# A change to a kernel

A Trainium2 kernel in raw Bass. Each change is traced through the code before it is run; then its result is given, and at the end why.

## The inputs

The reference program's inputs, by name, type and shape:

~~~text
L0_attn_x: float32 [8, 256, 128]
L0_attn_Wqkv: float32 [128, 384]
L0_attn_bqkv: float32 [384]
L0_attn_Wout: float32 [128, 128]
L0_attn_bout: float32 [128]
L0_attn_omega: float32 [2, 16, 8, 32]
L0_attn_quad_nodes: float32 [2]
L0_attn_quad_weights: float32 [2]
L0_ffn_wqkv: float32 [2, 128, 1536]
L0_ffn_q_scale: float32 [2, 64]
L0_ffn_k_scale: float32 [2, 64]
L0_ffn_wo: float32 [2, 512, 128]
L0_ffn_ln_g: float32 [2, 128]
L0_ffn_ln_b: float32 [2, 128]
L0_ffn_w1: float32 [2, 128, 682]
L0_ffn_b1: float32 [2, 682]
L0_ffn_w2: float32 [2, 341, 128]
L0_ffn_b2: float32 [2, 128]
~~~

## The kernel

This version passes the check below. Parts that the changes do not touch are left out, as marked.

~~~python
from contextlib import ExitStack
import concourse.bass as bass
import numpy as np
from concourse import mybir
P = 128
F32 = mybir.dt.float32
BF16 = mybir.dt.bfloat16
ALU = mybir.AluOpType
ACT = mybir.ActivationFunctionType
AXX = mybir.AxisListType.X
BATCH, SEQ, CH = 8, 256, 128
TILES = BATCH * SEQ // P
UPS = SEQ // P
DEPTH = 2
A_HEADS, A_DIM, A_M, A_R = 16, 8, 32, 2
A_FEAT = A_R * A_M
PAIRS = A_HEADS // 2
QUAD = 32
GROUPS = A_HEADS // (P // QUAD)
HALF = P // 2
CLIP = 20.0
HEADS, DIM, WIN = 8, 64, 64
INNER = HEADS * DIM
HP = HEADS // 2
QK_SCALE = -8.0
KEYS = 2 * WIN
VCOL = DIM + 1
MASKED = 1e30
HID = CH * 4 * 2 // 3
HCH = -(-HID // P)
HLAST = HID - (HCH - 1) * P
EPS = 1e-5
def shape_constants():
# ... lines 34 to 38 left out
    power = (t - SEQ // 2) / np.float32(WIN // 2)
# ... lines 40 to 52 left out
    masks = np.stack([np.stack([first[:, swap], mask], 1), np.stack([mask[:, swap], mask], 1)], 1)
    masks = np.concatenate([masks, masks])
    s = np.arange(P)
    causal = (s[:, None] <= s[None, :]).astype(np.float32)
    owner = (s[:, None] // A_DIM == np.arange(A_HEADS)[None, :]).astype(np.float32)
# ... lines 58 to 63 left out
def build(nc, x, Wqkv, bqkv, Wout, bout, omega, nodes, weights, wqkv, q_scale, k_scale, wo, ln_g, ln_b,
          w1, b1, w2, b2, c_rot_cos, c_rot_sin, c_masks, c_ident, c_causal, c_owner, c_node, out):
    with ExitStack() as ctx:
        def sb(name, shape, dt=F32):
            return ctx.enter_context(nc.sbuf_tensor(name, shape, dt))
        def sem(name):
            return ctx.enter_context(nc.semaphore(name))
        x1 = sb("x1", [P, TILES, CH])
        xc = sb("xc", [P, TILES, CH])
        ident = sb("ident", [P, P])
        ident_bf = sb("ident_bf", [P, P], BF16)
        causal = sb("causal", [P, P])
        owner = sb("owner", [P, A_HEADS])
        node_sel = sb("node_sel", [P, A_R])
        rot_cos = sb("rot_cos", [P, UPS, 2, DIM])
        rot_sin = sb("rot_sin", [P, UPS, 2, DIM])
        masks_f = sb("masks_f", [P, 2, 2, KEYS])
        masks = sb("masks", [P, 2, 2, HP, KEYS], BF16)
        a_wqkv = sb("a_wqkv", [P, 3 * CH])
        a_bqkv = sb("a_bqkv", [P, 3 * CH])
        a_wout = sb("a_wout", [P, CH])
        a_bout = sb("a_bout", [P, CH])
        omega_rows = sb("omega_rows", [P, A_R, A_M])
        omega_pad = sb("omega_pad", [P, A_HEADS, A_FEAT])
        quad = sb("quad", [P, 2, A_R])
        quad_t = sb("quad_t", [P, 8, A_R])
        feat_sel = sb("feat_sel", [P, 2, A_R])
        feat_bias = sb("feat_bias", [P, 2])
        feat_ends = sb("feat_ends", [P, 2])
        power = sb("power", [P, 4])
        x_st6 = sb("x_st6", [P, TILES, 6])
        x_st2 = sb("x_st2", [P, TILES, 2])
        x_rstd = sb("x_rstd", [P, TILES])
        st6 = sb("st6", [P, 3, UPS, 6])
        st2 = sb("st2", [P, 3, UPS, 2])
# ... lines 99 to 104 stand in the diff
        a_sq = sb("a_sq", [P, UPS, 2 * CH])
        a_qkn = sb("a_qkn", [P, UPS, 2 * CH])
        a_qkT = sb("a_qkT", [P, 2, 2, SEQ])
        a_exp = sb("a_exp", [P, 2, 4 * SEQ])
        a_f = sb("a_f", [P, 2, 4 * SEQ])
        a_S = sb("a_S", [P, 2, 4, SEQ + P])
        a_vz = sb("a_vz", [P, 3, UPS, A_HEADS, QUAD])
        a_oT = sb("a_oT", [P, 2, GROUPS, SEQ])
        a_den = sb("a_den", [P, 2, UPS, A_HEADS])
        a_o = sb("a_o", [P, UPS, CH])
        a_oT2 = sb("a_oT2", [P, SEQ])
        a_y = sb("a_y", [P, UPS, CH])
        b_wqkv = sb("b_wqkv", [P, 3 * INNER])
        b_wo = sb("b_wo", [P, HP, CH])
# ... lines 119 to 121 left out
        hT = sb("hT", [P, 2, SEQ + 1])
# ... lines 123 to 129 left out
        b_kT = sb("b_kT", [P, HP, 2 * UPS, WIN])
        b_v = sb("b_v", [P, UPS, HEADS, VCOL])
        b_vb = sb("b_vb", [P, UPS, HEADS, VCOL])
# ... lines 133 to 138 left out
        c_w1 = sb("c_w1", [P, 2, HCH * P])
        c_w2 = sb("c_w2", [P, HCH, CH])
        c_b1 = sb("c_b1", [P, 2, HCH])
        c_b2 = sb("c_b2", [P, CH])
        c_lg = sb("c_lg", [P, 1])
        c_lb = sb("c_lb", [P, 1])
        c_x = sb("c_x", [P, UPS, CH])
        c_hn = sb("c_hn", [P, UPS, CH])
        c_hT = sb("c_hT", [P, SEQ])
        c_st6 = sb("c_st6", [P, UPS, 6])
        c_st2 = sb("c_st2", [P, UPS, 2])
        c_rstd = sb("c_rstd", [P, UPS])
        c_gelu = sb("c_gelu", [P, HCH, SEQ])
        c_act = sb("c_act", [P, HCH, SEQ])
        f_y = sb("f_y", [P, TILES, CH])
        f_st6 = sb("f_st6", [P, TILES, 6])
        f_st2 = sb("f_st2", [P, TILES, 2])
# ... lines 156 to 163 stand in the diff
        out_stored = sem("out_stored")
        a_zeroed = sem("a_zeroed")
        zeroed = sem("zeroed")
        prep_dve = sem("prep_dve")
        root_in = sem("root_in")
        root_ready = sem("root_ready")
        quad_logs_in = sem("quad_logs_in")
        quad_logs = sem("quad_logs")
        feat_bias_ready = sem("feat_bias_ready")
        feat_ends_exp = sem("feat_ends_exp")
        prep_done = sem("prep_done")
        masks_ready = sem("masks_ready")
        x_var = sem("x_var")
        x_rstd_ready = sem("x_rstd_ready")
        a_var = [sem("a_var_out"), sem("a_var_in2")]
        a_rstd = [sem("a_rstd_out"), sem("a_rstd_in2")]
        a_ss_ready = sem("a_ss_ready")
        a_rn_ready = sem("a_rn_ready")
        den_ready = sem("den_ready")
        xn_ready = sem("xn_ready")
# ... lines 184 to 189 stand in the diff
        aqkn_ready = sem("aqkn_ready")
        aqkT_ps = sem("aqkT_ps")
        aqkT_sb = sem("aqkT_sb")
        feat_ps = sem("feat_ps")
        feat_exp = sem("feat_exp")
# ... lines 195 to 208 left out
        tables_ready = sem("tables_ready")
# ... lines 210 to 251 left out
        gelu_sb = sem("gelu_sb")
        act_ready = sem("act_ready")
        xb_ready = sem("xb_ready")
        w2_ps = sem("w2_ps")
        f_var = sem("f_var")
# ... lines 257 to 268 stand in the diff
        STEPS_B = TILES
        STEPS_C = BATCH
# ... lines 271 to 276 stand in the diff
            return flat(xt(buf, b, u))
# ... lines 278 to 294 stand in the diff
                sp.dma_start(qk_scale[:, l, 0, :], q_scale[l].partition_broadcast(P)).then_inc(const_loaded, 16)
                sp.dma_start(qk_scale[:, l, 1, :], k_scale[l].partition_broadcast(P)).then_inc(const_loaded, 16)
            def attn_weights(l):
                if l:
                    sp.wait_ge(wo_ps, l * STEPS_B)
                sp.dma_start(b_wqkv[:], wqkv[l]).then_inc(attn_w_loaded, 16)
                sp.dma_start(b_wo[:], wo[l].rearrange("(k p) n -> p k n", p=P)).then_inc(attn_w_loaded, 16)
            def ffn_weights(l):
                if l:
                    sp.wait_ge(xc_ready, (l + 1) * STEPS_C)
                    sp.wait_ge(fhnT_sb, l * STEPS_C)
                    sp.wait_ge(gelu_sb, l * STEPS_C)
                    sp.wait_ge(xb_ready, l * STEPS_C)
                else:
                    sp.wait_ge(zeroed, ZEROED)
                for g in range(2):
                    sp.dma_start(c_w1[:, g, 0:HID], w1[l][:, g * HID:(g + 1) * HID]).then_inc(ffn_w_loaded, 16)
                    for c in range(HCH):
                        n = P if c < HCH - 1 else HLAST
                        at = g * HID + c * P
                        sp.dma_start(c_b1[0:n, g, c:c + 1], b1[l][at:at + n].unsqueeze(1)).then_inc(ffn_w_loaded, 16)
                sp.dma_start(c_w2[:, 0:HCH - 1, :],
                             w2[l][0:(HCH - 1) * P].rearrange("(k p) n -> p k n", p=P)).then_inc(ffn_w_loaded, 16)
                sp.dma_start(c_w2[0:HLAST, HCH - 1, :], w2[l][(HCH - 1) * P:HID]).then_inc(ffn_w_loaded, 16)
                sp.dma_start(c_b2[:], b2[l].partition_broadcast(P)).then_inc(ffn_w_loaded, 16)
                sp.dma_start(c_lg[:], ln_g[l].unsqueeze(1)).then_inc(ffn_w_loaded, 16)
                sp.dma_start(c_lb[:], ln_b[l].unsqueeze(1)).then_inc(ffn_w_loaded, 16)
            def values_beside(l, i):
                m, u = l * STEPS_B + i, i % UPS
                sp.wait_ge(v_sb, m + 1)
                if m:
                    sp.wait_ge(vb_sb, 32 * m)
                else:
                    sp.wait_ge(zeroed, B_SET)
                for here, at in ((slice(0, WIN), u), (slice(WIN, P), 1 - u)):
                    sp.dma_start(b_vb[here, u], b_v[here, at]).then_inc(vb_sb, 16)
# ... lines 331 to 337 left out
            for f in range(PARTS):
                here = slice(f * TILES // PARTS, (f + 1) * TILES // PARTS)
                sp.wait_ge(f_ready, f + 1)
                sp.dma_start(ov[:, here, :], f_y[:, here, :]).then_inc(out_stored, 16)
            sp.wait_ge(out_stored, PARTS * 16)
        @block.gpsimd
        def _(pool):
            G = nc.gpsimd
# ... lines 346 to 348 left out
            def inverse_root(out, x):
                shape = list(out.shape)
                G.tensor_tensor(x, x, power[:, 2:3].broadcast_to(shape), ALU.add)
                pool.drain()
                return G.tensor_tensor(out, x, power[:, 0:1].broadcast_to(shape), ALU.pow)
            def copied(out, x, b):
                if isinstance(b, int):
                    return G.tensor_tensor(out, x, power[:, 3:4].unsqueeze(2).broadcast_to(list(out.shape)), ALU.add)
                return G.tensor_copy(out, x)
            def inverse_norm(out, x):
                G.tensor_tensor(out, x, power[:, 0:1].broadcast_to(list(out.shape)), ALU.pow)
                pool.drain()
                return G.tensor_scalar(out, out, 1e12, None, ALU.min)
            def a_rstds(i, g):
                pool.wait_ge(a_var[i], g + 1)
                at = i * (1 + g % 2)
                inverse_root(rstd[:, at], st2[:, at, :, 1]).then_inc(a_rstd[i], 1)
# ... lines 366 to 390 stand in the diff
                    for half in range(2):
                        here = slice(half * DIM // 2, (half + 1) * DIM // 2)
# ... lines 393 to 405 stand in the diff
                    pool.wait_ge(b_ss_ready, m + 1)
                    if m:
                        pool.wait_ge(rot_ready, m)
                    inverse_norm(b_rn[:], b_ss[:]).then_inc(b_rn_ready, 1)
                    pool.drain()
# ... lines 411 to 415 left out
                def stream_out(b):
                    copied(c_x[:], xt(xc, b, 0, UPS), b).then_inc(cx_ready, 1)
                    pool.drain()
                    G.tensor_tensor(xt(xc, b, 0, UPS), c_x[:], c_b2[:].unsqueeze(1).broadcast_to([P, UPS, CH]),
                                    ALU.add).then_inc(xb_ready, 1)
                def rstds(m):
                    pool.wait_ge(c_var, m + 1)
                    inverse_root(c_rstd[:], c_st2[:, :, 1]).then_inc(c_rstd_ready, 1)
# ... lines 424 to 442 left out
            for f in range(PARTS + 1):
                if f < PARTS:
                    here = slice(f * TILES // PARTS, (f + 1) * TILES // PARTS)
                    pool.wait_ge(f_var, f + 1)
                    inverse_root(f_rstd[:, here], f_st2[:, here, 1]).then_inc(f_rstd_ready, 1)
                if f >= 1:
                    here = slice((f - 1) * TILES // PARTS, f * TILES // PARTS)
                    pool.wait_ge(f_normed, f)
                    G.tensor_tensor(f_y[:, here, :], f_y[:, here, :], x1[:, here, :], ALU.add).then_inc(f_ready, 1)
        @block.scalar
        def _(act):
            def copy(dst, src):
                return nc.scalar.activation(dst, src, ACT.Copy)
# ... lines 456 to 458 left out
            nc.scalar.activation(quad_t[:, 1], quad_t[:, 0], ACT.Ln).then_inc(quad_logs, 1)
            def a_squares(b):
                act.wait_ge(aqk_sb, (b + 1) * UPS)
                act.wait_ge(a_ss_ready, b)
                nc.scalar.activation(a_sq[:], a_qk[:, b % 2], ACT.Square).then_inc(asq_sb, 1)
            def a_qkT_out(b):
                act.wait_ge(aqkT_ps, b + 1)
                copy(a_qkT[:, b % 2], bank[0][:].rearrange("p (a t) -> p a t", a=2)).then_inc(aqkT_sb, 1)
            def a_features_exp(t):
# ... lines 468 to 470 left out
                nc.scalar.activation(a_exp[:, t % 2], wide[0][:], ACT.Exp, bias=feat_bias[:, 0:1]).then_inc(feat_exp, 1)
# ... lines 472 to 475 left out
            def a_values_out(b, half):
# ... lines 477 to 479 left out
                copy(a_oT[:, b % 2, 2 * half:2 * half + 2],
                     wide[2][:, 512:1024].rearrange("p (g t) -> p g t", t=SEQ)).then_inc(aoT_sb, 1)
            def a_turned_out(b):
                act.wait_ge(ao2_ps, b + 1)
                copy(a_oT2[:], bank[1][:, 0:SEQ]).then_inc(ao2_sb, 1)
            def a_step(g):
                for j in range(4):
                    t = 4 * g + j
                    if t + 1 < 4 * BATCH:
                        a_features_exp(t + 1)
                    if j == 0 and 0 < g <= BATCH:
                        a_values_out(g - 1, 1)
                    if j == 2 and g < BATCH:
                        a_values_out(g, 0)
                    if t < 4 * BATCH:
# ... lines 495 to 514 stand in the diff
                a_step(g)
            act.wait_ge(zeroed, B_SET)
            for l in range(DEPTH):
                def b_shifted(i):
                    b, u = i // UPS % 2, i % UPS
                    act.wait_ge(hT_ps, l * STEPS_B + i + 1)
                    at = u * P
                    copy(hT[0:64, b, at:at + P], wide[0][0:64, 0:P]).then_inc(hT_sb, 1)
                    copy(hT[64:P, b, at + 1:at + 1 + P], wide[0][64:P, 0:P]).then_inc(hT_sb, 1)
# ... lines 524 to 533 left out
                def b_values(i):
# ... lines 535 to 539 left out
                    copy(b_v[:, i % UPS, :, 0:DIM], each).then_inc(v_sb, 1)
                def b_queries(i):
                    act.wait_ge(qT_ps, l * STEPS_B + i + 1)
                    copy(b_qT[:], wide[2][:, 512:1024].rearrange("p (k t) -> p k t", t=P)).then_inc(qT_sb, 1)
# ... lines 544 to 554 left out
                def b_weights_turned(i, half):
                    act.wait_ge(pT_ps, 2 * (l * STEPS_B + i) + half + 1)
                    where = bank[1][:] if half else wide[0][:, 512:1024]
                    copy(b_pT[:, half * HP:(half + 1) * HP], where.rearrange("p (h t) -> p h t", t=P)).then_inc(pT_sb, 1)
# ... lines 559 to 617 left out
        def _(dve):
            V = nc.vector
            def mult(out, a, b):
                return V.tensor_tensor(out, a, b, ALU.mult)
            def stats(tiles, st6, st2, own=True):
                if own:
                    dve.drain()
                for i, t in enumerate(tiles):
                    V.bn_stats(st6[:, i], t)
                dve.drain()
                for i in range(len(tiles)):
                    last = V.bn_aggr(st2[:, i], st6[:, i])
                return last
            def normalised(out, t, i, st2, rstd):
                return V.tensor_scalar(out, t, st2[:, i, 0:1], rstd[:, i:i + 1], ALU.subtract, ALU.mult)
            def then(ins):
                ins.then_inc(prep_dve, 1)
# ... lines 635 to 658 stand in the diff
                dve.wait_ge(asq_sb, b + 1)
# ... lines 660 to 668 stand in the diff
                    mult(a_qkn[:, u].rearrange("p (h d) -> p h d", d=A_DIM),
                         a_qk[:, b % 2, u].rearrange("p (h d) -> p h d", d=A_DIM),
                         r.broadcast_to([P, 2 * A_HEADS, A_DIM])).then_inc(aqkn_ready, 1)
            def a_features_clip(t):
                dve.wait_ge(feat_exp, t + 1)
                V.tensor_scalar(a_f[:, t % 2], a_exp[:, t % 2], feat_ends[:, 0:1], feat_ends[:, 1:2],
                                ALU.max, ALU.min).then_inc(feat_clip, 1)
            def a_scores_diag(t):
                dve.wait_ge(aS_ps, t + 1)
                mult(a_S[:, t % 2, :, 0:SEQ].rearrange("p i (a t) -> p i a t", t=P),
                     wide[1][:].rearrange("p (i a t) -> p i a t", i=4, t=P),
                     causal[:].unsqueeze(1).unsqueeze(1).broadcast_to([P, 4, 2, P])).then_inc(aS_diag, 1)
            def a_outputs(g):
# ... lines 682 to 687 left out
                V.reciprocal(a_den[:, 1], a_den[:, 0]).then_inc(den_ready, 1)
# ... lines 689 to 695 left out
            def a_projected(g):
                dve.wait_ge(ay_ps, g + 1)
                V.tensor_tensor(a_y[:], bank[1][:, 0:SEQ].rearrange("p (u c) -> p u c", u=UPS),
                                a_bout[:].unsqueeze(1).broadcast_to([P, UPS, CH]), ALU.add).then_inc(ay_sb, 1)
                stats([a_y[:, u] for u in range(UPS)], st6[:, 0], st2[:, 0]).then_inc(a_var[0], 1)
            def a_residual(g):
                dve.wait_ge(a_rstd[0], g + 1)
                for u in range(UPS):
                    normalised(a_y[:, u], a_y[:, u], u, st2[:, 0], rstd[:, 0])
                dve.drain()
                V.tensor_tensor(xt(x1, g, 0, UPS), xt(x1, g, 0, UPS), a_y[:], ALU.add)
                at = 1 + g % 2
                stats([one(x1, g, u) for u in range(UPS)], st6[:, at], st2[:, at]).then_inc(a_var[1], 1)
            def a_input2(g):
                dve.wait_ge(a_rstd[1], g + 1)
                for u in range(UPS):
                    ins = normalised(one(xc, g, u), one(x1, g, u), u, st2[:, 1 + g % 2], rstd[:, 1 + g % 2])
                ins.then_inc(xc_ready, 1)
            def a_step(g):
                for j in range(4):
# ... lines 716 to 727 stand in the diff
                        a_outputs(g - 1)
                    if j == 3 and 3 <= g < BATCH + 3:
                        a_input2(g - 3)
                    if t + 1 < 4 * BATCH:
# ... lines 732 to 775 stand in the diff
            for l in range(DEPTH):
                heads = "p (h d) -> p h d"
                halves = "p (h b d) -> p h b d"
                def b_cosine(i, a):
                    m, at = l * STEPS_B + i, l * UPS + i % UPS
                    if a == 0 and m:
                        dve.wait_ge(rot_ready, m)
                    here = slice(a * INNER, (a + 1) * INNER)
                    mult(b_ra[:, here].rearrange(heads, d=DIM), wide[1][:, here].rearrange(heads, d=DIM),
                         t_cos[:, at, a].unsqueeze(1).broadcast_to([P, HEADS, DIM])).then_inc(k_rot if a else q_rot, 1)
                def b_sine(i, a):
                    m, at = l * STEPS_B + i, l * UPS + i % UPS
                    if a and m:
                        dve.wait_ge(rot_sum, m)
                    here = slice(a * INNER, (a + 1) * INNER)
                    swapped = wide[1][:, here].rearrange(halves, h=HEADS, b=2)[:, :, ::-1, :]
                    mult(b_rb[:, here].rearrange(halves, h=HEADS, b=2), swapped,
                         t_sin[:, at, a].rearrange("p (b d) -> p b d", b=2).unsqueeze(1).broadcast_to(
                             [P, HEADS, 2, DIM // 2])).then_inc(k_rot if a else q_rot, 1)
                def b_squared_norms(i):
# ... lines 796 to 798 left out
                    V.tensor_reduce(out=b_ss[:], in_=b_sq[:].rearrange(heads, d=DIM),
                                    axis=AXX, op=ALU.add).then_inc(b_ss_ready, 1)
                def b_rotated(i):
# ... lines 802 to 804 left out
                    V.tensor_tensor(b_ra[:], b_ra[:], b_rb[:], ALU.add).then_inc(rot_sum, 1)
                def b_normalised(i):
# ... lines 807 to 811 left out
                    mult(b_qk_rot[:].rearrange(heads, d=DIM), b_ra[:].rearrange(heads, d=DIM),
                         b_rn[:].unsqueeze(2).broadcast_to([P, 2 * HEADS, DIM])).then_inc(rot_ready, 1)
# ... lines 814 to 858 left out
                tiles = [bank[1][:, u * CH:(u + 1) * CH] for u in range(UPS)]
# ... lines 860 to 866 left out
                def c_gated(m):
                    dve.wait_ge(w1_ps, m + 1)
                    dve.wait_ge(gelu_sb, m + 1)
                    for c in range(HCH):
                        V.scalar_tensor_tensor(out=c_act[:, c], in0=wide[0][:, c * SEQ:(c + 1) * SEQ],
                                               scalar=c_b1[:, 0, c:c + 1], in1=c_gelu[:, c],
                                               op0=ALU.add, op1=ALU.mult).then_inc(act_ready, 1)
                def c_added(m, b):
                    dve.wait_ge(xb_ready, m + 1)
                    V.tensor_tensor(xt(xc, b, 0, UPS), xt(xc, b, 0, UPS),
                                    wide[2][:, 0:SEQ].rearrange("p (u c) -> p u c", u=UPS),
                                    ALU.add).then_inc(xc_ready, 1)
# ... lines 879 to 899 left out
            dve.wait_ge(xc_ready, (DEPTH + 1) * STEPS_C)
            for f in range(PARTS + 1):
                if f < PARTS:
                    here = slice(f * TILES // PARTS, (f + 1) * TILES // PARTS)
                    stats([xc[:, i] for i in range(here.start, here.stop)], f_st6[:, here], f_st2[:, here],
                          own=False).then_inc(f_var, 1)
                if f >= 1:
                    dve.wait_ge(f_rstd_ready, f)
                    for i in range((f - 1) * TILES // PARTS, f * TILES // PARTS):
                        ins = normalised(f_y[:, i], xc[:, i], i, f_st2, f_rstd)
                    ins.then_inc(f_normed, 1)
# ... lines 911 to 924 stand in the diff
                for a in range(2):
                    for u in range(UPS):
                        last = T.transpose(bank[0][:, a * SEQ + u * P:a * SEQ + (u + 1) * P],
                                           a_qkn[:, u, a * CH:(a + 1) * CH], ident[:])
                last.then_inc(aqkT_ps, 1)
            def a_features(t):
                b, j = t // 4, t % 4
                if j == 0:
                    pe.wait_ge(aqkT_sb, b + 1)
                if t:
                    pe.wait_ge(feat_exp, t)
                for r in range(2):
                    rows, p = slice(r * HALF, (r + 1) * HALF), j + 4 * r
                    last = T.matmul(wide[0][:, r * 512:(r + 1) * 512],
                                    omega_pad[rows, 2 * p:2 * p + 2, :].rearrange("p a f -> p (a f)"),
                                    a_qkT[rows, b % 2].rearrange("p a t -> p (a t)"), start=True, stop=True)
                last.then_inc(feat_ps, 1)
            def a_scores(t):
                pe.wait_ge(feat_clip, t + 1)
# ... lines 944 to 949 stand in the diff
                    if keys == queries:
                        at = hh * 512 + r * SEQ + (1 - keys) * P
                        where = wide[1][:, at:at + P]
                    else:
                        at = hh * SEQ + r * P
                        where = wide[2][:, at:at + P]
                    return T.matmul(where, f[rows, r, 1, keys * P:(keys + 1) * P],
# ... lines 957 to 959 left out
                for n, (first, second) in enumerate(zip(off + diag, diag + off)):
# ... lines 961 to 967 left out
            def a_values(t):
# ... lines 969 to 971 left out
                if j == 0:
                    pe.wait_ge(av_sb, (b + 1) * UPS)
                if j % 2 == 0:
                    pe.wait_ge(aoT_sb, 2 * b + j // 2)
                at = 512 + j % 2 * SEQ
                for keys in range(UPS):
                    for i in range(4):
                        hh, r = i // 2, i % 2
                        weights = a_S[:, t % 2, i, 0:P] if keys else a_S[:, t % 2, i, P:P + SEQ]
# ... lines 981 to 1003 left out
            def a_step(g):
                for j in range(4):
                    t = 4 * g + j
                    if t + 1 < 4 * BATCH:
                        a_features(t + 1)
                    if 0 < t <= 4 * BATCH:
                        a_values(t - 1)
                    if j == 0 and 2 <= g < BATCH + 2:
                        a_out(g - 2)
                    if t < 4 * BATCH:
                        a_scores(t)
                    if j == 0 and g + 2 < BATCH:
# ... lines 1016 to 1022 stand in the diff
                    if j == 2 and 1 <= g <= BATCH:
                        if g + 1 < BATCH:
                            pe.wait_ge(aqkT_sb, g + 2)
                        if g >= 2:
                            pe.wait_ge(ay_sb, g - 1)
# ... lines 1028 to 1043 stand in the diff
            a_features(0)
            for g in range(BATCH + 2):
                a_step(g)
            pe.wait_ge(masks_ready, 2)
            for l in range(DEPTH):
                def b_input_turned(i):
# ... lines 1050 to 1053 left out
                    T.transpose(wide[0][:, 0:P], xc[:, i], ident[:]).then_inc(hT_ps, 1)
                def b_project(i, a, out):
                    at = i % UPS * P
# ... lines 1057 to 1068 left out
                def b_values(i):
                    if 0 < i < 3:
                        pe.wait_ge(v_sb, l * STEPS_B + i)
                    b_project(i, 2, bank[0][:]).then_inc(v_ps, 1)
                def b_turn(i, a, out):
                    for c in range(HP):
                        at = a * INNER + c * P
# ... lines 1076 to 1093 left out
                def b_scores(i):
# ... lines 1095 to 1098 left out
                    for k in range(HP):
                        for w in range(2):
                            slots = slice(u, u + 2 * UPS - 1, UPS) if w else slice(u, 4 - u, 3 - 2 * u)
                            for r in range(2):
                                rows = slice(r * DIM, (r + 1) * DIM)
                                at = r * 512 + k * KEYS
# ... lines 1105 to 1108 left out
                def b_weights_turned(i, half):
# ... lines 1110 to 1117 left out
                    where = bank[1][:] if half else wide[0][:, 512:1024]
# ... lines 1119 to 1121 left out
                def b_weighted(i, r):
# ... lines 1123 to 1126 left out
                    for k in range(HP):
                        h = 2 * k + r
                        at = h // 4 * 512 + h % 4 * VCOL
# ... lines 1130 to 1181 left out
                def c_back(m):
                    pe.wait_ge(fT_sb, m * 2 + 2)
                    for u in range(UPS):
                        at = u * P
# ... lines 1186 to 1253 left out
~~~

## The check

Each version is built for the chip and then run in the instruction-level simulator with its race detector on. The run must end, and the outputs must be finite and agree with the reference within bounds. A version can fail by a data race, a semaphore race, a deadlock, NaN or inf, wrong values, a read of memory that it has not written, or a refusal by the build. The simulator fills memory that was never written with NaN and refuses most reads of bytes that still belong to an earlier tile.

## Change 1, to the kernel above

~~~diff
--- before.py
+++ after.py
@@ -99,6 +99,7 @@
         rstd = sb("rstd", [P, 3, UPS])
         a_ss = sb("a_ss", [P, 2, UPS * 2 * A_HEADS])
         a_rn = sb("a_rn", [P, 2, UPS * 2 * A_HEADS])
+        a_root = sb("a_root", [P, 4, UPS * 2 * A_HEADS])
         xn = sb("xn", [P, TILES, CH])
         xnT_all = sb("xnT_all", [P, TILES, P])
         a_qk = sb("a_qk", [P, 2, UPS, 2 * CH])
@@ -156,8 +157,12 @@
         f_rstd = sb("f_rstd", [P, TILES])
         wide = [ctx.enter_context(nc.psum_tensor(f"wide{i}", [P, 1024], F32)) for i in range(3)]
         bank = [ctx.enter_context(nc.psum_tensor(f"bank{i}", [P, 512], F32)) for i in range(2)]
-        first_loaded = sem("first_loaded")
-        x_loaded = sem("x_loaded")
+        x_loaded = [sem(f"x_loaded{i}") for i in range(4)]
+        quad_loaded = sem("quad_loaded")
+        ident_loaded = sem("ident_loaded")
+        qkv_w_loaded = sem("qkv_w_loaded")
+        qkv_b_loaded = sem("qkv_b_loaded")
+        feat_loaded = sem("feat_loaded")
         const_loaded = sem("const_loaded")
         attn_w_loaded = sem("attn_w_loaded")
         ffn_w_loaded = sem("ffn_w_loaded")
@@ -184,6 +189,7 @@
         aqkv_ps = sem("aqkv_ps")
         aqk_sb = sem("aqk_sb")
         av_sb = sem("av_sb")
+        root_sb = sem("root_sb")
         xnT_all_ps = sem("xnT_all_ps")
         xnT_all_sb = sem("xnT_all_sb")
         asq_sb = sem("asq_sb")
@@ -257,12 +263,12 @@
         f_rstd_ready = sem("f_rstd_ready")
         f_normed = sem("f_normed")
         f_ready = sem("f_ready")
-        FIRST_LOADS = 6
-        X_LOADS = 2
-        CONST_LOADS = 10 + 2 * DEPTH
+        FEAT_LOADS = A_R + 2
+        CONST_LOADS = 6 + 2 * DEPTH
         ATTN_LOADS = 2
         FFN_LOADS = 13
-        TABLE_OPS = 3 * UPS * DEPTH
+        TABLE_OPS = 3 * UPS
+        FRONT = 4
         ZEROED = 5
         B_SET = ZEROED + 2
         PARTS = 4
@@ -271,6 +277,8 @@
         block = ctx.enter_context(nc.Block())
         def xt(buf, b, u=0, n=1):
             return buf[:, bass.ds(b * UPS + u, n), :]
+        def turn_at(g):
+            return max(1, 3 - 2 * g)
         def flat(t):
             return t.rearrange("p a c -> p (a c)")
         def one(buf, b, u):
@@ -278,17 +286,23 @@
         @block.sync
         def _(sp):
             xv = x.rearrange("b (u p) c -> p (b u) c", p=P)
-            for dst, src in ((x1[:, 0:UPS, :], xv[:, 0:UPS, :]), (quad[:, 0, :], nodes.partition_broadcast(P)),
-                             (quad[:, 1, :], weights.partition_broadcast(P)), (ident[:], c_ident),
-                             (a_wqkv[:], Wqkv), (a_bqkv[:], bqkv.partition_broadcast(P))):
-                sp.dma_start(dst, src).then_inc(first_loaded, 16)
+            def x_load(i, lo, hi):
+                sp.dma_start(x1[:, lo:hi, :], xv[:, lo:hi, :]).then_inc(x_loaded[i], 16)
+            x_load(0, 0, UPS)
+            x_load(1, UPS, 2 * UPS)
+            sp.dma_start(quad[:, 0, :], nodes.partition_broadcast(P)).then_inc(quad_loaded, 16)
+            sp.dma_start(quad[:, 1, :], weights.partition_broadcast(P)).then_inc(quad_loaded, 16)
+            sp.dma_start(ident[:], c_ident).then_inc(ident_loaded, 16)
+            sp.dma_start(a_wqkv[:], Wqkv).then_inc(qkv_w_loaded, 16)
             for r in range(A_R):
-                sp.dma_start(omega_rows[:, r, :], omega[r].rearrange("h d m -> (h d) m")).then_inc(const_loaded, 16)
-            for dst, src in ((owner, c_owner), (node_sel, c_node), (causal, c_causal), (masks_f, c_masks)):
-                sp.dma_start(dst[:], src).then_inc(const_loaded, 16)
-            for lo, hi in ((UPS, TILES // 2), (TILES // 2, TILES)):
-                sp.dma_start(x1[:, lo:hi, :], xv[:, lo:hi, :]).then_inc(x_loaded, 16)
-            for dst, src in ((rot_cos, c_rot_cos), (rot_sin, c_rot_sin), (a_wout, Wout)):
+                sp.dma_start(omega_rows[:, r, :], omega[r].rearrange("h d m -> (h d) m")).then_inc(feat_loaded, 16)
+            for dst, src in ((owner, c_owner), (node_sel, c_node)):
+                sp.dma_start(dst[:], src).then_inc(feat_loaded, 16)
+            x_load(2, 2 * UPS, 4 * UPS)
+            sp.dma_start(a_bqkv[:], bqkv.partition_broadcast(P)).then_inc(qkv_b_loaded, 16)
+            x_load(3, 4 * UPS, TILES)
+            for dst, src in ((causal, c_causal), (masks_f, c_masks), (rot_cos, c_rot_cos), (rot_sin, c_rot_sin),
+                             (a_wout, Wout)):
                 sp.dma_start(dst[:], src).then_inc(const_loaded, 16)
             sp.dma_start(a_bout[:], bout.partition_broadcast(P)).then_inc(const_loaded, 16)
             for l in range(DEPTH):
@@ -366,25 +380,11 @@
             def a_head_norms(b):
                 pool.wait_ge(a_ss_ready, b + 1)
                 inverse_norm(a_rn[:, b % 2], a_ss[:, b % 2]).then_inc(a_rn_ready, 1)
-            def x_rstds(i, tiles):
-                pool.wait_ge(x_var, i + 1)
-                inverse_root(x_rstd[:, tiles], x_st2[:, tiles, 1]).then_inc(x_rstd_ready, 1)
-            pool.wait_ge(root_in, 1)
-            G.tensor_tensor(quad_t[:, 4], quad_t[:, 3], power[:, 1:2].broadcast_to([P, A_R]),
-                            ALU.pow).then_inc(root_ready, 1)
-            x_rstds(0, slice(0, UPS))
-            G.memset(a_vz[:], 0.0).then_inc(a_zeroed, 1)
-            pool.wait_ge(a_zeroed, 1)
-            G.memset(a_vz[:, :, :, :, A_DIM:A_DIM + 1].rearrange("p b u h c -> p (b u h) c"), 1.0).then_inc(a_zeroed, 1)
-            x_rstds(1, slice(UPS, TILES))
-            a_head_norms(0)
-            a_head_norms(1)
-            for buf in (c_w1, c_w2, c_b1, hT, b_kT):
-                G.memset(buf[:], 0.0).then_inc(zeroed, 1)
-            for buf in (b_v, b_vb):
-                G.memset(buf[:], 1.0).then_inc(zeroed, 1)
-            pool.wait_ge(const_loaded, CONST_LOADS * 16)
-            for l in range(DEPTH):
+            def x_rstds(b):
+                here = slice(b * UPS, (b + 1) * UPS)
+                pool.wait_ge(x_var, b + 1)
+                inverse_root(x_rstd[:, here], x_st2[:, here, 1]).then_inc(x_rstd_ready, 1)
+            def tables(l):
                 for u in range(UPS):
                     at = l * UPS + u
                     G.tensor_tensor(t_cos[:, at], rot_cos[:, u], qk_scale[:, l], ALU.mult).then_inc(tables_ready, 1)
@@ -393,13 +393,33 @@
                         there = slice((1 - half) * DIM // 2, (2 - half) * DIM // 2)
                         G.tensor_tensor(t_sin[:, at, :, here], rot_sin[:, u, :, here],
                                         qk_scale[:, l, :, there], ALU.mult).then_inc(tables_ready, 1)
+            G.memset(a_vz[:], 0.0).then_inc(a_zeroed, 1)
+            pool.wait_ge(a_zeroed, 1)
+            G.memset(a_vz[:, :, :, :, A_DIM:A_DIM + 1].rearrange("p b u h c -> p (b u h) c"), 1.0).then_inc(a_zeroed, 1)
+            x_rstds(0)
+            pool.wait_ge(root_in, 1)
+            G.tensor_tensor(quad_t[:, 4], quad_t[:, 3], power[:, 1:2].broadcast_to([P, A_R]),
+                            ALU.pow).then_inc(root_ready, 1)
+            for b in range(1, FRONT):
+                x_rstds(b)
+            for pad in (c_w1[:, :, HID:HCH * P], c_w2[:, HCH - 1], c_b1[:], hT[:, :, 0:1], b_kT[:, :, 1::UPS, :]):
+                G.memset(pad, 0.0).then_inc(zeroed, 1)
+            for ones in (b_v[:, 1], b_v[:, 0, :, DIM:VCOL]):
+                G.memset(ones, 1.0).then_inc(zeroed, 1)
+            a_head_norms(1)
             for g in range(BATCH + 2):
                 if g >= 2:
                     a_rstds(0, g - 2)
+                if FRONT <= g + 3 < BATCH:
+                    x_rstds(g + 3)
                 if g + 2 < BATCH:
                     a_head_norms(g + 2)
                 if g >= 2:
                     a_rstds(1, g - 2)
+                if g == BATCH - 2:
+                    pool.wait_ge(const_loaded, CONST_LOADS * 16)
+                if BATCH - 2 <= g < BATCH - 2 + DEPTH:
+                    tables(g - (BATCH - 2))
             for l in range(DEPTH):
                 def head_norms(i):
                     m = l * STEPS_B + i
@@ -495,20 +515,26 @@
                         a_scores_off(t)
                     if j == 1 and g + 2 < BATCH:
                         a_squares(g + 2)
-                    if j == 1 and g + 1 < BATCH:
+                    if j == turn_at(g) and g + 1 < BATCH:
                         a_qkT_out(g + 1)
                     if j == 3 and 0 < g <= BATCH:
                         a_turned_out(g - 1)
-            for i, (where, lo, hi) in enumerate(((bank[0], 0, UPS), (wide[0], UPS, UPS + 8), (wide[1], UPS + 8, TILES))):
-                act.wait_ge(xnT_all_ps, i + 1)
-                copy(xnT_all[:, lo:hi], where[:, 0:(hi - lo) * P].rearrange("p (i t) -> p i t", t=P)
-                     ).then_inc(xnT_all_sb, 1)
-                if i == 0:
-                    a_squares(0)
-            a_squares(1)
+                    if j == 3 and g + 3 < BATCH:
+                        x_turned_out(g + 3)
+            def x_turned_out(b):
+                act.wait_ge(xnT_all_ps, b + 1)
+                where = (wide[0][:, 0:SEQ], wide[0][:, 512:512 + SEQ], wide[2][:, 0:SEQ])[b] if b < 3 else bank[0][:, 0:SEQ]
+                copy(xt(xnT_all, b, 0, UPS), where.rearrange("p (i t) -> p i t", t=P)).then_inc(xnT_all_sb, 1)
+            x_turned_out(0)
+            x_turned_out(1)
+            x_turned_out(2)
+            a_squares(0)
+            act.wait_ge(a_ss_ready, 1)
+            nc.scalar.activation(a_root[:, 0], a_ss[:, 0], ACT.Sqrt).then_inc(root_sb, 1)
             act.wait_ge(feat_bias_ready, 1)
             nc.scalar.activation(feat_ends[:], quad_t[:, 7], ACT.Exp).then_inc(feat_ends_exp, 1)
             a_qkT_out(0)
+            a_squares(1)
             act.wait_ge(prep_done, 1)
             a_features_exp(0)
             for g in range(BATCH + 1):
@@ -635,24 +661,31 @@
                 prep_count[0] += 1
                 dve.wait_ge(prep_dve, prep_count[0])
             prep_count = [0]
-            dve.wait_ge(first_loaded, FIRST_LOADS * 16)
             x_tiles = [x1[:, i] for i in range(TILES)]
-            stats(x_tiles[0:UPS], x_st6, x_st2, own=False).then_inc(x_var, 1)
+            def x_stats(b):
+                here = slice(b * UPS, (b + 1) * UPS)
+                stats(x_tiles[here], x_st6[:, here], x_st2[:, here], own=False).then_inc(x_var, 1)
+            dve.wait_ge(x_loaded[0], 16)
+            x_stats(0)
+            dve.wait_ge(quad_loaded, 2 * 16)
             V.tensor_scalar(quad_t[:, 0], quad[:, 1], 1.0 / A_M, 2.0 ** -63, ALU.mult, ALU.max).then_inc(quad_logs_in, 1)
             then(V.tensor_scalar(quad_t[:, 2], quad[:, 1], 0.0, None, ALU.is_gt))
             V.tensor_scalar(quad_t[:, 3], quad[:, 0], 0.0, 2.0, ALU.max, ALU.mult).then_inc(root_in, 1)
-            def x_normalised(i):
-                return normalised(xn[:, i], x1[:, i], i, x_st2, x_rstd)
+            def x_normalised(b):
+                dve.wait_ge(x_rstd_ready, b + 1)
+                for i in range(b * UPS, (b + 1) * UPS):
+                    normalised(xn[:, i], x1[:, i], i, x_st2, x_rstd).then_inc(xn_ready, 1)
             def a_biased(b):
                 dve.wait_ge(aqkv_ps, b + 1)
+                where = [wide[1][:, 0:512], wide[1][:, 512:1024]] if b == 1 else [bank[0][:], bank[1][:]]
                 for u in range(UPS):
-                    V.tensor_tensor(a_qk[:, b % 2, u], bank[u][:, 0:2 * CH], a_bqkv[:, 0:2 * CH],
+                    V.tensor_tensor(a_qk[:, b % 2, u], where[u][:, 0:2 * CH], a_bqkv[:, 0:2 * CH],
                                     ALU.add).then_inc(aqk_sb, 1)
                 if b >= 3:
                     dve.wait_ge(av_done, 2 * (b - 2))
                 for u in range(UPS):
                     V.tensor_tensor(a_vz[:, b % 3, u, :, 0:A_DIM],
-                                    bank[u][:, 2 * CH:3 * CH].rearrange("p (h d) -> p h d", d=A_DIM),
+                                    where[u][:, 2 * CH:3 * CH].rearrange("p (h d) -> p h d", d=A_DIM),
                                     a_bqkv[:, 2 * CH:3 * CH].rearrange("p (h d) -> p h d", d=A_DIM),
                                     ALU.add).then_inc(av_sb, 1)
             def a_squared_norms(b):
@@ -660,9 +693,9 @@
                 V.tensor_reduce(out=a_ss[:, b % 2], in_=a_sq[:].rearrange("p u (h d) -> p (u h) d", d=A_DIM),
                                 axis=AXX, op=ALU.add).then_inc(a_ss_ready, 1)
             def a_normalised(b):
-                dve.wait_ge(a_rn_ready, b + 1)
                 dve.wait_ge(aqk_sb, (b + 1) * UPS)
                 if b >= 1:
+                    dve.wait_ge(a_rn_ready, b)
                     dve.wait_ge(aqkT_ps, b)
                 for u in range(UPS):
                     r = a_rn[:, b % 2, u * 2 * A_HEADS:(u + 1) * 2 * A_HEADS].unsqueeze(2)
@@ -716,12 +749,18 @@
                     t = 4 * g + j
                     if j == 0 and 2 <= g < BATCH + 2:
                         a_projected(g - 2)
-                    if j == 1 and g + 1 < BATCH:
+                    if j == 0 and FRONT <= g + 3 < BATCH:
+                        x_stats(g + 3)
+                    if j == turn_at(g) and g + 1 < BATCH:
                         a_normalised(g + 1)
                     if j == 1 and g + 2 < BATCH:
                         a_biased(g + 2)
                     if j == 2 and g + 2 < BATCH:
                         a_squared_norms(g + 2)
+                    if j == 2 and g + 3 < BATCH:
+                        x_normalised(g + 3)
+                    if j == 1 and g == BATCH:
+                        masks_set()
                     if j == 2 and 2 <= g < BATCH + 2:
                         a_residual(g - 2)
                     if j == 3 and 1 <= g <= BATCH:
@@ -732,44 +771,63 @@
                         a_features_clip(t + 1)
                     if t < 4 * BATCH:
                         a_scores_diag(t)
-            dve.wait_ge(x_rstd_ready, 1)
-            for i in range(UPS):
-                x_normalised(i).then_inc(xn_ready, 1)
-            dve.wait_ge(x_loaded, X_LOADS * 16)
-            stats(x_tiles[UPS:], x_st6[:, UPS:], x_st2[:, UPS:], own=False).then_inc(x_var, 1)
-            dve.wait_ge(a_zeroed, 2)
-            a_biased(0)
-            a_squared_norms(0)
-            dve.wait_ge(x_rstd_ready, 2)
-            for i in range(UPS, TILES):
-                x_normalised(i).then_inc(xn_ready, 1)
-            a_biased(1)
-            a_squared_norms(1)
-            dve.wait_ge(const_loaded, CONST_LOADS * 16)
-            V.tensor_copy(masks[:].rearrange("p a b k j -> p (a b) k j"),
-                          masks_f[:].rearrange("p a b j -> p (a b) j").unsqueeze(2).broadcast_to([P, 4, HP, KEYS])
-                          ).then_inc(masks_ready, 1)
-            V.tensor_copy(ident_bf[:], ident[:]).then_inc(masks_ready, 1)
+            def masks_set():
+                V.tensor_copy(masks[:].rearrange("p a b k j -> p (a b) k j"),
+                              masks_f[:].rearrange("p a b j -> p (a b) j").unsqueeze(2).broadcast_to([P, 4, HP, KEYS])
+                              ).then_inc(masks_ready, 1)
+                V.tensor_copy(ident_bf[:], ident[:]).then_inc(masks_ready, 1)
+            def a_norms_inverted():
+                dve.wait_ge(root_sb, 1)
+                n, y, r, ss = a_root[:, 1], a_root[:, 2], a_root[:, 3], a_ss[:, 0]
+                then(V.tensor_scalar(n, a_root[:, 0], 1e-12, None, ALU.max))
+                then(V.reciprocal(y, n))
+                then(mult(r, ss, y))
+                then(V.scalar_tensor_tensor(out=n, in0=r, scalar=-0.5, in1=y, op0=ALU.mult, op1=ALU.mult))
+                then(V.scalar_tensor_tensor(out=r, in0=n, scalar=1.5, in1=y, op0=ALU.add, op1=ALU.mult))
+                then(V.tensor_scalar(a_rn[:, 0], r, 1e12, None, ALU.min))
+            dve.wait_ge(x_loaded[1], 16)
+            x_stats(1)
+            x_normalised(0)
+            x_normalised(1)
+            dve.wait_ge(x_loaded[2], 16)
+            x_stats(2)
+            dve.wait_ge(feat_loaded, FEAT_LOADS * 16)
             dve.wait_ge(root_ready, 1)
             then(mult(omega_rows[:], omega_rows[:], quad_t[:, 4].unsqueeze(2).broadcast_to([P, A_R, A_M])))
-            then(mult(omega_pad[:],
-                           omega_rows[:].rearrange("p r m -> p (r m)").unsqueeze(1).broadcast_to([P, A_HEADS, A_FEAT]),
-                           owner[:].unsqueeze(2).broadcast_to([P, A_HEADS, A_FEAT])))
+            mult(omega_pad[:],
+                 omega_rows[:].rearrange("p r m -> p (r m)").unsqueeze(1).broadcast_to([P, A_HEADS, A_FEAT]),
+                 owner[:].unsqueeze(2).broadcast_to([P, A_HEADS, A_FEAT]))
+            x_normalised(2)
             dve.wait_ge(quad_logs, 1)
             then(V.tensor_scalar(quad_t[:, 1], quad_t[:, 1], 0.5, None, ALU.mult))
             then(V.tensor_tensor(quad_t[:, 5], quad_t[:, 1], quad[:, 0], ALU.subtract))
             then(mult(feat_sel[:, 0], quad_t[:, 5], node_sel[:]))
             then(mult(feat_sel[:, 1], quad_t[:, 1], node_sel[:]))
             then(V.tensor_reduce(out=feat_bias[:], in_=feat_sel[:], axis=AXX, op=ALU.add))
-            then(V.tensor_scalar(quad_t[:, 7, 0:1], feat_bias[:, 1:2], -CLIP, None, ALU.add))
-            V.tensor_scalar(quad_t[:, 7, 1:2], feat_bias[:, 1:2], CLIP, None, ALU.add).then_inc(feat_bias_ready, 1)
+            V.tensor_scalar(quad_t[:, 7, 0:1], feat_bias[:, 1:2], -CLIP, None, ALU.add)
+            then(V.tensor_scalar(quad_t[:, 7, 1:2], feat_bias[:, 1:2], CLIP, None, ALU.add))
+            V.tensor_copy(quad_t[:, 5], quad_t[:, 4]).then_inc(feat_bias_ready, 1)
+            dve.wait_ge(a_zeroed, 2)
+            dve.wait_ge(qkv_b_loaded, 16)
+            a_biased(0)
             then(mult(feat_sel[:, 0], quad_t[:, 2], node_sel[:]))
             then(V.tensor_reduce(out=feat_sel[:, 1, 0:1], in_=feat_sel[:, 0], axis=AXX, op=ALU.add))
+            a_squared_norms(0)
+            x_stats(3)
+            a_norms_inverted()
+            a_normalised(0)
             dve.wait_ge(feat_ends_exp, 1)
             then(mult(feat_ends[:], feat_ends[:], feat_sel[:, 1, 0:1].broadcast_to([P, 2])))
             V.tensor_copy(quad_t[:, 5], quad_t[:, 4]).then_inc(prep_done, 1)
-            a_normalised(0)
+            a_biased(1)
+            a_squared_norms(1)
+            dve.wait_ge(x_loaded[3], 16)
+            dve.wait_ge(const_loaded, CONST_LOADS * 16)
             a_features_clip(0)
+            for g in range(BATCH + 3):
+                a_step(g)
+            for l in range(DEPTH):
+                dve.wait_ge(tables_ready, (l + 1) * TABLE_OPS)
             for g in range(BATCH + 3):
                 a_step(g)
             dve.wait_ge(tables_ready, TABLE_OPS)
@@ -911,14 +969,16 @@
         @block.tensor
         def _(pe):
             T = nc.tensor
-            def x_turned(tiles, where, at):
-                for i in tiles:
-                    pe.wait_ge(xn_ready, i + 1)
-                    last = T.transpose(where[:, (i - at) * P:(i - at + 1) * P], xn[:, i], ident[:])
-                return last
+            def x_turned(b, where):
+                for u in range(UPS):
+                    pe.wait_ge(xn_ready, b * UPS + u + 1)
+                    last = T.transpose(where[:, u * P:(u + 1) * P], xn[:, b * UPS + u], ident[:])
+                last.then_inc(xnT_all_ps, 1)
             def a_qkv(b):
+                pe.wait_ge(xnT_all_sb, b + 1)
+                where = [wide[1][:, 0:512], wide[1][:, 512:1024]] if b == 1 else [bank[0][:], bank[1][:]]
                 for u in range(UPS):
-                    last = T.matmul(bank[u][:, 0:3 * CH], xnT_all[:, b * UPS + u], a_wqkv[:], start=True, stop=True)
+                    last = T.matmul(where[u][:, 0:3 * CH], xnT_all[:, b * UPS + u], a_wqkv[:], start=True, stop=True)
                 last.then_inc(aqkv_ps, 1)
             def a_qk_turned(b):
                 pe.wait_ge(aqkn_ready, (b + 1) * UPS)
@@ -944,6 +1004,8 @@
                 if t:
                     pe.wait_ge(aS_diag, t)
                     pe.wait_ge(aS_off, t)
+                else:
+                    pe.wait_ge(av_sb, 2 * UPS)
                 f = a_f[:, t % 2].rearrange("p (r a t) -> p r a t", r=2, a=2)
                 def block(hh, r, keys, queries):
                     rows = slice(hh * HALF, (hh + 1) * HALF)
@@ -1016,7 +1078,7 @@
                         if g >= 2:
                             pe.wait_ge(ay_sb, g - 1)
                         a_qkv(g + 2)
-                    if j == 1 and g + 1 < BATCH:
+                    if j == turn_at(g) and g + 1 < BATCH:
                         if g + 2 < BATCH:
                             pe.wait_ge(av_sb, (g + 3) * UPS)
                         a_qk_turned(g + 1)
@@ -1028,16 +1090,18 @@
                         a_turned_back(g - 1)
                     if j == 3 and 1 <= g <= BATCH:
                         a_out_turned(g - 1)
-            pe.wait_ge(first_loaded, FIRST_LOADS * 16)
-            x_turned(range(UPS), bank[0], 0).then_inc(xnT_all_ps, 1)
-            pe.wait_ge(xnT_all_sb, 1)
+                    if j == 3 and g + 3 < BATCH:
+                        if g == 0:
+                            pe.wait_ge(aqkT_sb, 2)
+                        x_turned(g + 3, bank[0])
+            pe.wait_ge(ident_loaded, 16)
+            pe.wait_ge(qkv_w_loaded, 16)
+            x_turned(0, wide[0][:, 0:512])
             a_qkv(0)
-            x_turned(range(UPS, UPS + 8), wide[0], UPS).then_inc(xnT_all_ps, 1)
-            x_turned(range(UPS + 8, TILES), wide[1], UPS + 8).then_inc(xnT_all_ps, 1)
+            x_turned(1, wide[0][:, 512:1024])
+            x_turned(2, wide[2][:, 0:512])
+            a_qkv(1)
             pe.wait_ge(av_sb, UPS)
-            pe.wait_ge(xnT_all_sb, 2)
-            a_qkv(1)
-            pe.wait_ge(av_sb, 2 * UPS)
             a_qk_turned(0)
             pe.wait_ge(prep_done, 1)
             pe.wait_ge(xnT_all_sb, 3)
~~~

### Trace

1. Hunks in order.
   - Buffers: adds `a_root` [P,4,64] F32.
   - Semaphores: `first_loaded` is replaced by `x_loaded[0..3]`, `quad_loaded`, `ident_loaded`, `qkv_w_loaded`, `qkv_b_loaded` and `feat_loaded`; adds `root_sb`.
   - Constants: CONST_LOADS is 6+2·DEPTH, TABLE_OPS is per layer (6), FRONT=4.
   - SP: loads are reordered and x is split into four.
   - Pool: `x_rstds(b)` per batch, smaller pad memsets, `tables(l)` at g=6,7.
   - ACT: `x_turned_out`, a Sqrt into `a_root`, `turn_at`.
   - DVE: `x_stats`, `x_normalised(b)`, `a_biased` with wide[1] for b=1, `masks_set` at g=8, `a_norms_inverted`, a new prologue, and the tail with the step loop.
   - PE: `x_turned(b, where)`, `a_qkv` waits on `xnT_all_sb`, and a new wait in `a_scores`.

2. Load counts. CONST_LOADS=10: `causal`, masks, cos, sin, `a_wout` and `a_bout` are 6, and q/k scales are 4. FEAT_LOADS=4: two omega, `owner`, `node_sel`. `x_load(2, 2 * UPS, 4 * UPS)` covers tiles 4 to 7, so `x_stats(2)` and `x_stats(3)` are behind `x_loaded[2]`; `x_stats(4)` follows `dve.wait_ge(x_loaded[3], 16)`. The counts agree.

3. Does the prologue deadlock? PE `x_turned(0)` needs `xn_ready` 1 and 2. DVE `x_stats(0)` lets Pool `x_rstds(0)` run; `root_in` then comes from DVE before `x_stats(1)`. DVE passes `x_normalised(0..2)`, since Pool supplies `x_rstd_ready` 1, 2, 3. PE `a_qkv(0)` waits `xnT_all_sb` 1, given by ACT's first `x_turned_out`. DVE `a_biased(0)` gives `aqk_sb` 2, ACT `a_squares(0)` gives `asq_sb` 1, DVE gives `a_ss_ready` 1, ACT gives `root_sb` 1. `a_normalised(0)` gives `aqkn_ready` 2, PE turns, ACT `a_qkT_out(0)` passes. `a_squares(1)` needs `aqk_sb` 4, from `a_biased(1)`, which comes after `feat_ends_exp`; ACT issues that Exp before `a_qkT_out(0)`. The chain runs through.

4. Front PSUM. `x_turned(0)` and `x_turned(1)` use the two banks of wide[0], and `x_turned(2)` the first bank of wide[2]. `pe.wait_ge(xnT_all_sb, 3)` precedes the first features write. `a_qkv(1)` fills wide[1], and `a_scores(0)` waits `av_sb` 4, i.e. both batches are read out. At g=0, j=3, `x_turned(3, bank[0])` waits `aqkT_sb` 2, so bank[0] is drained. At g=1, `aqkT_sb` 3 is awaited at j=2, before j=3's turn. Closed.

5. `a_rn_ready` is now shifted by one, as slot 0's first value comes from DVE. Pool's `a_head_norms(1)` makes it 1; `a_normalised(1)` waits for 1; `a_normalised(7)` waits for 7, which `a_head_norms(7)` makes. Consistent.

6. Per-batch statistics in steps. At g=1, j=0, DVE `x_stats(4)` gives `x_var` 5; Pool's g=1 trip runs `x_rstds(4)`; DVE j=2 `x_normalised(4)` waits for 5. At g=2 Pool first runs `a_rstds(0,0)`, whose `a_var[0]` comes from `a_projected(0)` at j=0, ahead of `x_stats(5)`. No cycle. At g=4 the last batch, 7, is handled likewise.

7. DVE tail, read literally after the change: `a_features_clip(0)`, then `for g in range(BATCH + 3): a_step(g)`, then waits for `tables_ready` 6 and 12, then again `for g in range(BATCH + 3): a_step(g)`, then `dve.wait_ge(tables_ready, TABLE_OPS)`. Question: is one of the two loops a removed line? The second loop is unmarked context and the first is a `+` line. The hunk header says 63 new lines; counting both loops gives 63, and the next hunk's offset (911 to 969, 58) equals 39+19. So DVE runs all eleven steps twice.

8. Does the second pass block? Tables arrive: Pool issues 12 increments by g=7, so the middle waits pass. In pass two every wait is a `wait_ge` on a count already reached: `aqkT_ps`, `feat_exp`, `aS_ps`, `ay_ps`, `a_rstd`, `x_rstd_ready`. Nothing blocks, and nothing orders the pass against PE's first layer work.

9. What do the others do meanwhile? PE runs `for g in range(BATCH + 2)` once, then waits `masks_ready` 2, which `masks_set` raised in DVE's g=8 of pass one, and enters the layer loop. `xc_ready` reaches 8 at the end of pass one (g=3 to 10). PE then does `T.transpose(wide[0][:, 0:P], xc[:, i], ident[:])` and the projections. The query/key projections land in wide[1], since `b_cosine` reads `wide[1][:, here]`; values go to `bank[0][:]`. The exact waits at lines 1050 to 1068 are left out, but they are unchanged lines, written for a DVE that makes one pass.

10. DVE's pass two at g=0 runs `a_scores_diag(0)`, which reads `wide[1][:]`, and `a_biased(2)`, which reads bank[0] and bank[1]. The first meets PE's first layer writes of wide[1], with no printed wait ahead of them on a semaphore raised after pass two's reads. The Trainium skill's PSUM page says two engines on one bank and quadrant at once raise a collision, and its overview says engines run unsynchronised apart from semaphores. Later, `a_input2` rewrites `xc` while PE transposes from it and ACT, SP and PE are on layer work: another unordered pair, in SBUF.

11. Could values merely go wrong instead? `V.tensor_tensor(xt(x1, g, 0, UPS), xt(x1, g, 0, UPS), a_y[:], ALU.add)` runs again from a different bank[1], so `x1` is corrupted as well. `xc_ready` also goes to 16 before the first layer ends, so the SP wait `(l + 1) * STEPS_C` for l=1 and the DVE final wait 24 are met early, adding further unordered accesses. That extra count comes from DVE alone, in order.

12. Weighing: the repeated loop is certain on every schedule. Wrong numbers would be seen only at the end; the unordered PSUM and `xc` accesses come first, with the race detector on. A deadlock looks unlikely since pass two's waits are met. The forecast is a data race between DVE's second run of the attention steps and PE's layer phase.

Verdict before the run: it fails with a data race (chance of passing: 3 in 100).

### Result

The version deadlocked.

~~~text
DeadlockException: Deadlock detected!
simulate(): machine quiescent with 10 timeline(s) still parked — deadlock:
  Core 0: PE waits for ACT, ACT waits for PE.
  The program has branches, so an instruction said to be still to come may never run.
  Core 0: PE is stuck at I-4350 (EventSemaphore, just before kernel.py:998): aqkT_sb (Sem143) is 1 and must be >= 2. ACT I-791 (Activation, kernel.py:475) would add 1, but comes 3 instructions after I-786, where ACT is stuck; 6 more instructions would add to it.
  Core 0: ACT is stuck at I-786 (EventSemaphore, just before kernel.py:491): feat_ps (Sem144) is 4 and must be >= 5. PE I-4352 (Matmult, kernel.py:998) would add 1, but comes 2 instructions after I-4350, where PE is stuck; 27 more instructions would add to it.
  Core 0: PL is stuck at I-292 (TensorTensor, kernel.py:365): x_var (Sem124) is 4 and must be >= 5. DVE I-2229 (BNStatsAggregate, kernel.py:655) would add 1, but comes 6 instructions after I-2222, where DVE is stuck; 7 more instructions would add to it.
  Core 0: SP is stuck at I-92 (EventSemaphore, just before kernel.py:344): v_sb (Sem175) is 0 and must be >= 1. ACT I-1035 (Activation, kernel.py:475) would add 1, but comes 146 instructions after I-786,
~~~

## Trying a fix

PE needs `aqkT_sb` 2, count 1; ACT needs `feat_ps` 5, count 4. At g=0, j=3 PE issues `a_features(4)`, which waits for batch 1's `a_qkT`, before its own `a_qk_turned(1)`; ACT issues `a_features_exp(4)` before `a_qkT_out(1)`. The added `max(1, 3 - 2 * g)` gives 3 at g=0. The turn must finish before j=3; `max(1, 2 - g)` moves it for all three engines, later than the old 1. DVE and Pool hold on behind it. The `x_var` line confirms step 7's fault: 1 + 7 additions remain, although batches 4 to 7 need four, so DVE has two passes. The added `a_step` loop stays, the second goes, and each layer waits for its own tables. The SP line is cut.

~~~diff
--- before.py
+++ after.py
@@ -279,5 +279,5 @@
             return buf[:, bass.ds(b * UPS + u, n), :]
         def turn_at(g):
-            return max(1, 3 - 2 * g)
+            return max(1, 2 - g)
         def flat(t):
             return t.rearrange("p a c -> p (a c)")
@@ -829,8 +829,4 @@
             for l in range(DEPTH):
                 dve.wait_ge(tables_ready, (l + 1) * TABLE_OPS)
-            for g in range(BATCH + 3):
-                a_step(g)
-            dve.wait_ge(tables_ready, TABLE_OPS)
-            for l in range(DEPTH):
                 heads = "p (h d) -> p h d"
                 halves = "p (h b d) -> p h b d"
~~~

At g=0, j=2 `a_normalised(1)` needs `a_rn_ready` 1 from Pool's front, PE needs `av_sb` 6 from j=1, and ACT copies after `a_scores_off(2)`. Thus `aqkT_sb` 2 arrives before `a_features(4)`, and also before `x_turned(3, bank[0])`. One DVE pass leaves `xc_ready` at 8, and Pool raises 6 table counts per layer in order. The remaining risk is in the layers, which have not run yet: the smaller pads rest on left-out readers. Chance of passing: 82 in 100.

The patched version passed the check.

The pass confirms that the g = 0 cycle is gone and that nothing hidden behind it fails the check; the patched version was not run on a chip. It cures both faults, giving up one j of the delay at g = 0. "The turn must finish before j=3" is too strict: turn and copy could also stand first in the j = 3 trip. Neither hunk was tested alone.

## Why change 1 failed

The rule: on an engine that issues in program order, an increment that a wait needs may not depend on anything placed behind that wait. Before the change `if j == 1 and g + 1 < BATCH` kept turn and copy two trips of j ahead of batch 1's features.

The second fault's rule: a loop that trades counts with other engines has to run as many times on each as its counts assume, here once; `wait_ge` lets a repeated pass through on counts already reached.

The cycle lies in the code. The hang page of the Trainium skill lists unsatisfiable semaphore waits as a cause, so a chip would hang too (not run).

The trace in hindsight. No step evaluated `turn_at`; step 1 only named it. Step 4 came closest: "At g=0, j=3, `x_turned(3, bank[0])` waits `aqkT_sb` 2, so bank[0] is drained" took the wait as met without asking who raises it. Step 3 traced only the prologue, and step 8 tested blocking only in the second pass. Step 12's "A deadlock looks unlikely since pass two's waits are met" therefore rested on a first pass whose trip g = 0 no step had run through on PE and ACT; step 6's "No cycle" covered only Pool and DVE from g = 1.

Putting g = 0 into `max(1, 3 - 2 * g)` and reading the j = 3 body of PE's `a_step` from the top would have shown the cycle.

Step 7 read the doubled DVE loop correctly, and the patched version keeps one loop. But PE stops at g = 0 of its one pass and never reaches the layer loop, so the race forecast in step 12 could not come first, and no run tested it. Steps 8 to 11 likewise took pass one as finished, which this version never reaches.

To carry over. When a change moves a producer to a later slot of a software-pipelined loop, evaluate the slot for the first trips and check, on each engine, that it still stands before the first consumer's wait in issue order.
